# A change to a kernel

A Trainium2 kernel in Tile for eight cores. Each change is traced through the code before it is run; then its result is given, and at the end why.

## The inputs

From the reference program:

~~~python
kernel_name = 'mk_conv_seq_d2_conv_nchw128_r2_b4e403'
~~~

The reference program's inputs, by name, type and shape, before any split over the cores:

~~~text
x: bfloat16 [16, 64, 64, 64]
L0_conv_w1: bfloat16 [64, 64, 3, 3]
L0_conv_b1: bfloat16 [64]
L0_conv_w2: bfloat16 [64, 64, 3, 3]
L0_conv_b2: bfloat16 [64]
L1_conv_qkv_w: bfloat16 [192, 64]
L1_conv_o1_w: bfloat16 [64, 64]
L1_conv_o2_w: bfloat16 [64, 64]
L1_conv_kln_w: bfloat16 [8, 1, 8]
L1_conv_kln_b: bfloat16 [8, 1, 8]
L1_conv_vln_w: bfloat16 [8, 1, 8]
L1_conv_vln_b: bfloat16 [8, 1, 8]
~~~

## The kernel

This version passes the check below.

~~~python
import numpy as np
from concourse import mybir, bass
from concourse.libnrt import PhysicalAddress, get_dma_mask_from_physical, logical_to_physical_core_id
ACTF = mybir.ActivationFunctionType
ALU = mybir.AluOpType
AX = mybir.AxisListType
BF = mybir.dt.bfloat16
F32 = mybir.dt.float32
ENG = mybir.EngineType
def input_shard_spec():
    return {"x": (("core_a", "core_b", "hbm"), None, None, None)}
def kernel(tc, ins, outs):
    nc = tc.nc
    out = outs[0]
    x = ins["x"]
    N = 4096
    eye = np.eye(128, dtype=np.float32)
    idx = np.arange(128)
    same = (idx[:, None] // 8 == idx[None, :] // 8).astype(np.float32)
    centre = eye - same / 8.0
    hm = (idx[:, None] % 64 // 8 == np.arange(8)[None, :]).astype(np.float32)
    mats = nc.inline_tensor(np.concatenate([eye, centre], axis=1).astype(np.float32))
    msk = nc.inline_tensor(np.concatenate([same[:, :64] / N, same[:, :64], hm], axis=1).astype(np.float32))
    with (
        tc.sbuf_pool(name="sb", bufs=1) as sb,
        tc.sbuf_pool(name="wk", bufs=2) as wk,
        tc.psum_pool(name="pcv", bufs=4) as pcv,
        tc.psum_pool(name="pkv", bufs=3) as pkv,
        tc.psum_pool(name="prs", bufs=1) as prs,
    ):
        wn = sb.tile([128, 576], BF, name="wn")
        nc.sync.dma_start(out=wn[0:64, :], in_=ins["L0_conv_w1"].rearrange("o i a b -> o (i a b)"))
        nc.scalar.dma_start(out=wn[64:128, :], in_=ins["L0_conv_w2"].rearrange("o i a b -> o (i a b)"))
        mat = sb.tile([128, 2, 128], BF, name="mat")
        nc.gpsimd.dma_start(out=mat[:], in_=mats[:].rearrange("p (a f) -> p a f", a=2))
        xs = [sb.tile([128, 32, 64], BF, name=f"xs{i}") for i in range(2)]
        for h in range(2):
            eng = nc.sync if h == 0 else nc.scalar
            eng.dma_start(out=xs[0][64 * h:64 * h + 64], in_=x[0][:, 32 * h:32 * h + 32, :])
        for h in range(2):
            nc.sync.dma_start(out=xs[1][64 * h:64 * h + 64], in_=x[1][:, 32 * h:32 * h + 32, :])
        bias_h = sb.tile([128, 2], BF, name="bias_h")
        for h in range(2):
            nc.sync.dma_start(out=bias_h[64 * h:64 * h + 64, 0:1], in_=ins["L0_conv_b1"].rearrange("(a b) -> a b", b=1))
            nc.sync.dma_start(out=bias_h[64 * h:64 * h + 64, 1:2], in_=ins["L0_conv_b2"].rearrange("(a b) -> a b", b=1))
        mk = sb.tile([128, 136], F32, name="mk")
        nc.gpsimd.dma_start(out=mk[:], in_=msk[:])
        qkvw = ins["L1_conv_qkv_w"].rearrange("(h t d) i -> t h d i", t=3, d=8)
        wvk = sb.tile([128, 2, 64], BF, name="wvk")
        lm = sb.tile([128, 2, 64], BF, name="lm")
        on2 = sb.tile([64, 2, 64], BF, name="on2")
        for d in range(2):
            nc.gpsimd.dma_start(out=wvk[0:64, d, :], in_=qkvw[2])
            nc.gpsimd.dma_start(out=wvk[64:128, d, :], in_=qkvw[1])
            nc.gpsimd.dma_start(out=lm[0:64, d, :], in_=ins["L1_conv_o1_w"][:, :])
            nc.gpsimd.dma_start(out=lm[64:128, d, :], in_=qkvw[0])
            nc.gpsimd.dma_start(out=on2[:, d, :], in_=ins["L1_conv_o2_w"][:, :])
        kb = sb.tile([64, 2, 64], BF, name="kb")
        for j, n in enumerate(("L1_conv_kln_w", "L1_conv_kln_b")):
            src = ins[n].rearrange("h a d -> a (h d)").broadcast_to((64, 64))
            nc.gpsimd.dma_start(out=kb[:, j, :], in_=src)
        colh = sb.tile([128, 2], BF, name="colh")
        for j, s in enumerate(("w", "b")):
            nc.gpsimd.dma_start(out=colh[0:64, j:j + 1], in_=ins[f"L1_conv_vln_{s}"].rearrange("h a d -> (h d) a"))
            nc.gpsimd.dma_start(out=colh[64:128, j:j + 1], in_=ins[f"L1_conv_kln_{s}"].rearrange("h a d -> (h d) a"))
        XT = [sb.tile([128, 34, 66], BF, name=f"XT{i}") for i in range(2)]
        T = [sb.tile([128, 66, 34], BF, name=f"T{i}") for i in range(2)]
        XF = [sb.tile([128, 32, 64], BF, name=f"XF{i}") for i in range(2)]
        OA = [sb.tile([128, 2048], BF, name=f"OA{i}") for i in range(2)]
        stage = [sb.tile([128, 8, 2048], BF, name=f"stage{i}") for i in range(2)]
        for i in range(2):
            nc.gpsimd.memset(XT[i][:], 0.0)
            nc.gpsimd.memset(T[i][:], 0.0)
        MT = [sb.tile([128, 128], BF, name=f"MT{i}") for i in range(2)]
        o2bd = sb.tile([128, 128], BF, name="o2bd")
        for t in (*MT, o2bd):
            nc.gpsimd.memset(t[:], 0.0)
        rh = [sb.tile([128, 64], BF, name=f"rh{i}") for i in range(2)]
        ident = mat[:, 0, :]
        centre_t = mat[:, 1, :]
        wr = sb.tile([128, 9, 2, 64], BF, name="wr")
        wnv = wn[:].rearrange("p (i t) -> p t i", t=9)
        nc.vector.tensor_copy(wr[:, :, 0, :], wnv)
        nc.scalar.copy(wr[:, :, 1, :], wnv)
        W1 = sb.tile([128, 9, 64], BF, name="W1")
        W2 = sb.tile([128, 9, 64], BF, name="W2")
        bias = sb.tile([128, 2], F32, name="bias")
        nc.vector.tensor_copy(bias[:, 0:1], bias_h[:, 0:1])
        nc.vector.tensor_scalar(bias[:, 1:2], bias_h[:, 1:2], 1.0 / 3.0, None, op0=ALU.mult)
        for a, b in ((0, 5), (5, 9)):
            pw = pkv.tile([128, 5, 128], BF, name="pw", tag="kv")
            for t in range(a, b):
                nc.tensor.transpose(pw[:, t - a, :], wr[:, t, :, :].rearrange("p a b -> p (a b)"), ident)
            nc.scalar.copy(W1[:, a:b, :], pw[:, 0:b - a, 0:64])
            nc.vector.tensor_scalar(W2[:, a:b, :], pw[:, 0:b - a, 64:128], 1.0 / 3.0, None, op0=ALU.mult)
        for i in range(2):
            nc.vector.tensor_copy(XT[i][:, 1:33, 1:65], xs[i][:])
            nc.vector.tensor_copy(XT[i][0:64, 33, 1:65], xs[i][64:128, 0, :])
            nc.vector.tensor_copy(XT[i][64:128, 0, 1:65], xs[i][0:64, 31, :])
        b1 = bias[:, 0:1]
        b2 = bias[:, 1:2]
        def conv1_round(i, k):
            ps = [pcv.tile([128, 16, 32], F32, name="ps", tag="cv") for _ in range(2)]
            for t in range(9):
                dy, dx = divmod(t, 3)
                for r in range(2):
                    for c in range(2):
                        nc.tensor.matmul(
                            ps[r][64 * c:64 * c + 64],
                            W1[64 * r:64 * r + 64, t, :],
                            XT[i][64 * r:64 * r + 64, 16 * k + dy:16 * k + dy + 16, 32 * c + dx:32 * c + dx + 32],
                            start=(t == 0), stop=(t == 8),
                        )
            for r in range(2):
                lo = 32 * r + 16 * k + 1
                for o, s, cs, ci, co in (
                    (0, 0, 128, slice(0, 32), slice(1, 33)),
                    (0, 64, 64, slice(0, 1), slice(33, 34)),
                    (64, 0, 64, slice(31, 32), slice(0, 1)),
                ):
                    dst = T[i][o:o + cs, lo:lo + 16, co]
                    src = ps[r][s:s + cs, :, ci]
                    if r == 0:
                        nc.scalar.activation(dst, src, ACTF.Relu, bias=b1[s:s + cs], scale=1.0)
                    else:
                        nc.vector.tensor_scalar(dst, src, b1[s:s + cs], 0.0, op0=ALU.add, op1=ALU.max)
        def conv2_round(i, k, last):
            ps = [pcv.tile([128, 16, 32], F32, name="ps", tag="cv") for _ in range(2)]
            for t in range(9):
                dy, dx = divmod(t, 3)
                for r in range(2):
                    for c in range(2):
                        lo = 32 * c + 16 * k + dy
                        nc.tensor.matmul(
                            ps[r][64 * c:64 * c + 64],
                            W2[64 * r:64 * r + 64, t, :],
                            T[i][64 * r:64 * r + 64, lo:lo + 16, dx:dx + 32],
                            start=(t == 0), stop=(t == 8),
                        )
            lo = 16 * k + 1
            for r in range(2):
                cs = slice(32 * r + 1, 32 * r + 33)
                xv = XT[i][:, lo:lo + 16, cs]
                nc.vector.scalar_tensor_tensor(out=xv, in0=ps[r][:], scalar=b2, in1=xv, op0=ALU.add, op1=ALU.add)
                if last:
                    nc.vector.tensor_scalar(XF[i][:, 16 * k:16 * k + 16, 32 * r:32 * r + 32], xv, 0.0, None, op0=ALU.max)
            if not last:
                if k == 0:
                    nc.vector.tensor_copy(XT[i][0:64, 33, 1:65], XT[i][64:128, 1, 1:65])
                else:
                    nc.vector.tensor_copy(XT[i][64:128, 0, 1:65], XT[i][0:64, 32, 1:65])
        def conv_round(i, n):
            conv, k = divmod(n, 2)
            if conv % 2 == 0:
                conv1_round(i, k)
            else:
                conv2_round(i, k, conv == 5)
        WVK = sb.tile([128, 128], BF, name="WVK")
        O1T = sb.tile([64, 64], BF, name="O1T")
        Q = sb.tile([128, 64], F32, name="Q")
        WW = sb.tile([64, 64], F32, name="WW")
        BK = sb.tile([64, 64], F32, name="BK")
        col = sb.tile([128, 3], F32, name="col")
        bvm = sb.tile([64, 64], BF, name="bvm")
        def l1_setup():
            p = prs.tile([128, 128], F32, name="p_wvk", tag="rs")
            nc.tensor.matmul(p[:], wvk[:].rearrange("p a b -> p (a b)"), centre_t, start=True, stop=True)
            nc.scalar.copy(WVK[:], p[:])
            p = prs.tile([128, 64], F32, name="p_o2", tag="rs")
            nc.tensor.matmul(p[:], on2[:].rearrange("p a b -> p (a b)"), ident[0:64, 0:64], start=True, stop=True)
            nc.scalar.copy(o2bd[0:64, 0:64], p[0:64, :])
            nc.scalar.copy(o2bd[64:128, 64:128], p[64:128, :])
            p = prs.tile([64, 64], F32, name="p_o1", tag="rs")
            nc.tensor.matmul(p[:], lm[0:64, 0, :], ident[0:64, 0:64], start=True, stop=True)
            nc.scalar.copy(O1T[:], p[:])
            nc.vector.tensor_copy(col[:, 0:2], colh[:])
            nc.vector.tensor_scalar(col[:, 2:3], col[:, 0:1], 1.0 / N, None, op0=ALU.mult)
            nc.vector.scalar_tensor_tensor(out=WW[:], in0=kb[:, 0, :], scalar=col[0:64, 0:1], in1=mk[0:64, 0:64], op0=ALU.mult, op1=ALU.mult)
            nc.vector.scalar_tensor_tensor(out=BK[:], in0=kb[:, 1, :], scalar=col[0:64, 0:1], in1=mk[0:64, 0:64], op0=ALU.mult, op1=ALU.mult)
            nc.vector.tensor_scalar(bvm[:], mk[0:64, 64:128], col[0:64, 1:2], None, op0=ALU.mult)
            p = prs.tile([128, 64], F32, name="p_q", tag="rs")
            nc.tensor.matmul(p[64:128, :], bvm[:], O1T[:], start=True, stop=True)
            nc.scalar.copy(Q[64:128, :], p[64:128, :])
            for i in range(2):
                nc.vector.tensor_copy(rh[i][0:64, :], ident[0:64, 0:64])
        S = {}
        MV = {}
        def kv_round(i, k):
            s_t = wk.tile([128, 16, 128], BF, name="s_t", tag="s_t")
            mv = wk.tile([128, 16, 80], BF, name="mv", tag="mv")
            ss = wk.tile([128, 16, 16], F32, name="ss", tag="ss")
            S[i, k], MV[i, k] = s_t, mv
            xf = XF[i][:].rearrange("p a b -> p (a b)")
            for g in range(2):
                ps = [pkv.tile([128, 4, 128], F32, name="pk", tag="kv") for _ in range(2)]
                for s in range(4):
                    for r in range(2):
                        for c in range(2):
                            m = 16 * k + 8 * g + 2 * s + c
                            nc.tensor.matmul(
                                ps[r][64 * c:64 * c + 64, s, :],
                                xf[64 * r:64 * r + 64, 64 * m:64 * m + 64],
                                WVK[64 * r:64 * r + 64, :],
                                start=True, stop=True,
                            )
                for r in range(2):
                    a = 8 * g + 4 * r
                    sq = wk.tile([128, 4, 128], BF, name="sq", tag="sq")
                    nc.scalar.copy(s_t[:, a:a + 4, :], ps[r][:])
                    nc.vector.tensor_tensor(sq[:], s_t[:, a:a + 4, :], s_t[:, a:a + 4, :], op=ALU.mult)
                    nc.vector.tensor_reduce(ss[:, a:a + 4, :], sq[:].rearrange("p g (h d) -> p g h d", d=8), axis=AX.X, op=ALU.add)
            sd = wk.tile([128, 16, 16], F32, name="sd", tag="sd")
            nc.scalar.activation(sd[:], ss[:], ACTF.Sqrt, scale=1.0 / 7.0)
            nc.vector.tensor_scalar(sd[:], sd[:], 1e-5, None, op0=ALU.add)
            with nc.allow_low_precision(reason="bf16 operands for matmul"):
                nc.vector.reciprocal(mv[:, :, 64:80], sd[:])
            rr = wk.tile([128, 16, 8], BF, name="rr", tag="rr")
            nc.vector.tensor_tensor(rr[:], mv[:, :, 64:72], mv[:, :, 72:80], op=ALU.mult)
            nc.vector.tensor_tensor(
                mv[:, :, 0:64].rearrange("p g (h d) -> p g h d", d=8),
                s_t[:, :, 64:128].rearrange("p g (h d) -> p g h d", d=8),
                rr[:].rearrange("p g (h o) -> p g h o", o=1).broadcast_to((128, 16, 8, 8)),
                op=ALU.mult,
            )
        R = {}
        def r_round(i, k):
            if k == 0:
                R[i] = prs.tile([128, 80], F32, name="R", tag="rs")
            for g in range(16):
                nc.tensor.matmul(R[i][:], S[i, k][:, g, :], MV[i, k][:, g, :], start=(k == 0 and g == 0), stop=(k == 1 and g == 15))
        def mix(i):
            Rt = R[i]
            t1 = wk.tile([64, 64], F32, name="t1", tag="t1")
            sv = wk.tile([128, 2], F32, name="sv", tag="sv")
            j8 = wk.tile([128, 8], F32, name="j8", tag="j8")
            kvt = wk.tile([64, 64], BF, name="kvt", tag="kvt")
            nc.vector.scalar_tensor_tensor(out=j8[0:64], in0=Rt[0:64, 64:72], scalar=1.0, in1=mk[0:64, 128:136], op0=ALU.mult, op1=ALU.mult, accum_out=sv[0:64, 0:1])
            nc.vector.scalar_tensor_tensor(out=j8[64:128], in0=Rt[64:128, 72:80], scalar=col[64:128, 2:3], in1=mk[64:128, 128:136], op0=ALU.mult, op1=ALU.mult, accum_out=sv[64:128, 0:1])
            nc.vector.tensor_tensor(t1[:], Rt[0:64, 0:64], WW[:], op=ALU.mult)
            nc.vector.scalar_tensor_tensor(out=kvt[:], in0=BK[:], scalar=sv[0:64, 0:1], in1=t1[:], op0=ALU.mult, op1=ALU.add)
            nc.vector.tensor_tensor(sv[64:128, 1:2], sv[64:128, 0:1], col[64:128, 1:2], op=ALU.add)
            G = prs.tile([128, 64], F32, name="G", tag="rs")
            nc.tensor.matmul(G[64:128, :], kvt[:], O1T[:], start=True, stop=True)
            nc.vector.scalar_tensor_tensor(out=rh[i][64:128, :], in0=Q[64:128, :], scalar=sv[64:128, 1:2], in1=G[64:128, :], op0=ALU.mult, op1=ALU.add)
            Mp = prs.tile([128, 64], F32, name="Mp", tag="rs")
            nc.tensor.matmul(Mp[:], lm[:].rearrange("p a b -> p (a b)"), rh[i][:], start=True, stop=True)
            nc.vector.tensor_copy(MT[i][0:64, 0:64], Mp[0:64, :])
            nc.scalar.copy(MT[i][64:128, 64:128], Mp[64:128, :])
        def u_chunks(i, qs):
            xf = XF[i][:].rearrange("p a b -> p (a b)")
            gs = {}
            for q in qs:
                p = pkv.tile([128, 512], F32, name="pu", tag="kv")
                nc.tensor.matmul(p[:], MT[i][:], xf[:, 512 * q:512 * q + 512], start=True, stop=True)
                g1 = wk.tile([128, 512], BF, name="g1", tag="g1")
                nc.scalar.activation(g1[:], p[:], ACTF.Gelu)
                gs[q] = g1
            for q in qs:
                p = pkv.tile([128, 512], F32, name="pu2", tag="kv")
                nc.tensor.matmul(p[:], ident, xf[:, 512 * q:512 * q + 512], start=True, stop=False)
                nc.tensor.matmul(p[:], o2bd[:], gs[q][:], start=False, stop=True)
                nc.scalar.activation(OA[i][:, 512 * q:512 * q + 512], p[:], ACTF.Gelu)
        def ship(cc, i, pc):
            lo, n = 1024 * pc, 1024
            order = (1, 2, 4, 5, 6, 3, 7)
            for arm in tc.SwitchCoreId([ENG.Pool, ENG.SP], n=128):
                rank = arm.logical % 8
                root_l = arm.logical - rank
                def phys(r):
                    return logical_to_physical_core_id(root_l + r, arm.pa.node_id, trn_type="TRN2")
                root = phys(0)
                rpa = PhysicalAddress.from_phys(root, node_id=arm.pa.node_id)
                base = 7 * (2 * i + pc)
                if rank == 0:
                    cc.wait_entry_barrier(synchronizes=[stage[i][:, 0, lo:lo + n]])
                    def put(img, src):
                        d = out[img].rearrange("c (a h) w -> a c (h w)", a=2)
                        nc.sync.dma_start(out=d[:, :, lo:lo + n], in_=src)
                    put(i, OA[i][:, lo:lo + n])
                    for r in order:
                        cnt = bin(get_dma_mask_from_physical(phys(r), root)).count("1")
                        cc.wait_inc(cc.sems[base + r - 1], cnt, acquire=[stage[i][:, r, lo:lo + n]])
                        put(2 * r + i, stage[i][:, r, lo:lo + n])
                else:
                    mask = get_dma_mask_from_physical(arm.pa.phys, root)
                    cc.remote_dma(stage[i][:, rank, lo:lo + n], OA[i][:, lo:lo + n], remote_sem=cc.sems[base + rank - 1],
                                  pid=rpa.pnc, routing_id=rpa.rid, dma_engine_mask=mask)
        with tc.collective(replica_groups=[list(range(8))], shared_outs=[stage[0][:], stage[1][:]], sems=28) as cc:
            with tc.manual_schedule(engines={ENG.PE}):
                for g in range(6):
                    conv_round(0, 2 * g)
                    conv_round(0, 2 * g + 1)
                    if g == 0:
                        l1_setup()
                    conv_round(1, g)
                kv_round(0, 0)
                kv_round(0, 1)
                conv_round(1, 6)
                r_round(0, 0)
                r_round(0, 1)
                conv_round(1, 7)
                mix(0)
                conv_round(1, 8)
                u_chunks(0, (0, 1))
                ship(cc, 0, 0)
                conv_round(1, 9)
                u_chunks(0, (2, 3))
                ship(cc, 0, 1)
                conv_round(1, 10)
                conv_round(1, 11)
                kv_round(1, 0)
                kv_round(1, 1)
                r_round(1, 0)
                r_round(1, 1)
                mix(1)
                u_chunks(1, (0, 1))
                ship(cc, 1, 0)
                u_chunks(1, (2, 3))
                ship(cc, 1, 1)
~~~

## The check

Each version is built for the chip and then run in the instruction-level simulator with its race detector on. The run must end, and the outputs must be finite and agree with the reference within bounds. A version can fail by a data race, a semaphore race, a deadlock, NaN or inf, wrong values, a read of memory that it has not written, or a refusal by the build. The simulator fills memory that was never written with NaN and refuses most reads of bytes that still belong to an earlier tile. Tile gives a tile its slot at its first write; tiles of one tag take their slots in the order in which the code first writes them, while other ready work may be reordered; a deadlock over slots is found when the kernel is built.

## Change 1, to the kernel above

~~~diff
--- before.py
+++ after.py
@@ -1,5 +1,6 @@
 import numpy as np
 from concourse import mybir, bass
+from concourse.masks import make_identity
 from concourse.libnrt import PhysicalAddress, get_dma_mask_from_physical, logical_to_physical_core_id
 ACTF = mybir.ActivationFunctionType
 ALU = mybir.AluOpType
@@ -14,12 +15,12 @@
     out = outs[0]
     x = ins["x"]
     N = 4096
+    idx = np.arange(128)
     eye = np.eye(128, dtype=np.float32)
-    idx = np.arange(128)
     same = (idx[:, None] // 8 == idx[None, :] // 8).astype(np.float32)
-    centre = eye - same / 8.0
     hm = (idx[:, None] % 64 // 8 == np.arange(8)[None, :]).astype(np.float32)
-    mats = nc.inline_tensor(np.concatenate([eye, centre], axis=1).astype(np.float32))
+    gones = (idx[:, None] // 8 == np.arange(16)[None, :]).astype(np.float32)
+    mats = nc.inline_tensor(np.concatenate([eye - same / 8.0, gones], axis=1).astype(np.float32))
     msk = nc.inline_tensor(np.concatenate([same[:, :64] / N, same[:, :64], hm], axis=1).astype(np.float32))
     with (
         tc.sbuf_pool(name="sb", bufs=1) as sb,
@@ -28,33 +29,38 @@
         tc.psum_pool(name="pkv", bufs=3) as pkv,
         tc.psum_pool(name="prs", bufs=1) as prs,
     ):
+        zz = sb.tile([128, 512], BF, name="zz")
+        nc.vector.memset(zz[:], 0.0)
+        ident = sb.tile([128, 128], BF, name="ident")
+        make_identity(nc, ident[:])
+        ident = ident[:]
         wn = sb.tile([128, 576], BF, name="wn")
+        xs = [sb.tile([128, 34, 64], BF, name=f"xs{i}") for i in range(2)]
         nc.sync.dma_start(out=wn[0:64, :], in_=ins["L0_conv_w1"].rearrange("o i a b -> o (i a b)"))
         nc.scalar.dma_start(out=wn[64:128, :], in_=ins["L0_conv_w2"].rearrange("o i a b -> o (i a b)"))
-        mat = sb.tile([128, 2, 128], BF, name="mat")
-        nc.gpsimd.dma_start(out=mat[:], in_=mats[:].rearrange("p (a f) -> p a f", a=2))
-        xs = [sb.tile([128, 32, 64], BF, name=f"xs{i}") for i in range(2)]
-        for h in range(2):
-            eng = nc.sync if h == 0 else nc.scalar
-            eng.dma_start(out=xs[0][64 * h:64 * h + 64], in_=x[0][:, 32 * h:32 * h + 32, :])
-        for h in range(2):
-            nc.sync.dma_start(out=xs[1][64 * h:64 * h + 64], in_=x[1][:, 32 * h:32 * h + 32, :])
+        nc.sync.dma_start(out=xs[0][0:64, 1:18, :], in_=x[0][:, 0:17, :])
+        nc.scalar.dma_start(out=xs[0][64:128, 0:18, :], in_=x[0][:, 31:49, :])
+        nc.sync.dma_start(out=xs[0][0:64, 18:34, :], in_=x[0][:, 17:33, :])
+        nc.sync.dma_start(out=xs[0][64:128, 18:33, :], in_=x[0][:, 49:64, :])
+        nc.sync.dma_start(out=xs[1][0:64, 1:34, :], in_=x[1][:, 0:33, :])
+        nc.sync.dma_start(out=xs[1][64:128, 0:33, :], in_=x[1][:, 31:64, :])
         bias_h = sb.tile([128, 2], BF, name="bias_h")
         for h in range(2):
-            nc.sync.dma_start(out=bias_h[64 * h:64 * h + 64, 0:1], in_=ins["L0_conv_b1"].rearrange("(a b) -> a b", b=1))
-            nc.sync.dma_start(out=bias_h[64 * h:64 * h + 64, 1:2], in_=ins["L0_conv_b2"].rearrange("(a b) -> a b", b=1))
+            for j in range(2):
+                nc.gpsimd.dma_start(out=bias_h[64 * h:64 * h + 64, j:j + 1], in_=ins[f"L0_conv_b{j + 1}"].rearrange("(a b) -> a b", b=1))
+        mat = sb.tile([128, 144], BF, name="mat")
+        nc.gpsimd.dma_start(out=mat[:], in_=mats[:])
         mk = sb.tile([128, 136], F32, name="mk")
         nc.gpsimd.dma_start(out=mk[:], in_=msk[:])
         qkvw = ins["L1_conv_qkv_w"].rearrange("(h t d) i -> t h d i", t=3, d=8)
         wvk = sb.tile([128, 2, 64], BF, name="wvk")
         lm = sb.tile([128, 2, 64], BF, name="lm")
         on2 = sb.tile([64, 2, 64], BF, name="on2")
-        for d in range(2):
-            nc.gpsimd.dma_start(out=wvk[0:64, d, :], in_=qkvw[2])
-            nc.gpsimd.dma_start(out=wvk[64:128, d, :], in_=qkvw[1])
-            nc.gpsimd.dma_start(out=lm[0:64, d, :], in_=ins["L1_conv_o1_w"][:, :])
-            nc.gpsimd.dma_start(out=lm[64:128, d, :], in_=qkvw[0])
-            nc.gpsimd.dma_start(out=on2[:, d, :], in_=ins["L1_conv_o2_w"][:, :])
+        nc.gpsimd.dma_start(out=wvk[0:64, 0, :], in_=qkvw[2])
+        nc.gpsimd.dma_start(out=wvk[64:128, 0, :], in_=qkvw[1])
+        nc.gpsimd.dma_start(out=lm[0:64, 0, :], in_=ins["L1_conv_o1_w"][:, :])
+        nc.gpsimd.dma_start(out=lm[64:128, 0, :], in_=qkvw[0])
+        nc.gpsimd.dma_start(out=on2[:, 0, :], in_=ins["L1_conv_o2_w"][:, :])
         kb = sb.tile([64, 2, 64], BF, name="kb")
         for j, n in enumerate(("L1_conv_kln_w", "L1_conv_kln_b")):
             src = ins[n].rearrange("h a d -> a (h d)").broadcast_to((64, 64))
@@ -65,38 +71,46 @@
             nc.gpsimd.dma_start(out=colh[64:128, j:j + 1], in_=ins[f"L1_conv_kln_{s}"].rearrange("h a d -> (h d) a"))
         XT = [sb.tile([128, 34, 66], BF, name=f"XT{i}") for i in range(2)]
         T = [sb.tile([128, 66, 34], BF, name=f"T{i}") for i in range(2)]
-        XF = [sb.tile([128, 32, 64], BF, name=f"XF{i}") for i in range(2)]
-        OA = [sb.tile([128, 2048], BF, name=f"OA{i}") for i in range(2)]
+        XF = [sb.tile([128, 4, 512], BF, name=f"XF{i}") for i in range(2)]
+        OA = [sb.tile([128, 32, 64], BF, name=f"OA{i}") for i in range(2)]
         stage = [sb.tile([128, 8, 2048], BF, name=f"stage{i}") for i in range(2)]
         for i in range(2):
-            nc.gpsimd.memset(XT[i][:], 0.0)
-            nc.gpsimd.memset(T[i][:], 0.0)
+            nc.vector.memset(xs[i][0:64, 0:1, :], 0.0)
+            nc.vector.memset(xs[i][64:128, 33:34, :], 0.0)
+            for j in (0, 65):
+                nc.vector.memset(XT[i][:, :, j:j + 1], 0.0)
+                nc.vector.memset(T[i][:, j:j + 1, :], 0.0)
+            nc.vector.memset(T[i][0:64, :, 0:1], 0.0)
+            nc.vector.memset(T[i][64:128, :, 33:34], 0.0)
         MT = [sb.tile([128, 128], BF, name=f"MT{i}") for i in range(2)]
         o2bd = sb.tile([128, 128], BF, name="o2bd")
         for t in (*MT, o2bd):
             nc.gpsimd.memset(t[:], 0.0)
         rh = [sb.tile([128, 64], BF, name=f"rh{i}") for i in range(2)]
-        ident = mat[:, 0, :]
-        centre_t = mat[:, 1, :]
-        wr = sb.tile([128, 9, 2, 64], BF, name="wr")
+        centre_t = mat[:, 0:128]
+        gones_t = mat[:, 128:144]
         wnv = wn[:].rearrange("p (i t) -> p t i", t=9)
-        nc.vector.tensor_copy(wr[:, :, 0, :], wnv)
-        nc.scalar.copy(wr[:, :, 1, :], wnv)
         W1 = sb.tile([128, 9, 64], BF, name="W1")
         W2 = sb.tile([128, 9, 64], BF, name="W2")
         bias = sb.tile([128, 2], F32, name="bias")
         nc.vector.tensor_copy(bias[:, 0:1], bias_h[:, 0:1])
         nc.vector.tensor_scalar(bias[:, 1:2], bias_h[:, 1:2], 1.0 / 3.0, None, op0=ALU.mult)
-        for a, b in ((0, 5), (5, 9)):
-            pw = pkv.tile([128, 5, 128], BF, name="pw", tag="kv")
-            for t in range(a, b):
-                nc.tensor.transpose(pw[:, t - a, :], wr[:, t, :, :].rearrange("p a b -> p (a b)"), ident)
-            nc.scalar.copy(W1[:, a:b, :], pw[:, 0:b - a, 0:64])
-            nc.vector.tensor_scalar(W2[:, a:b, :], pw[:, 0:b - a, 64:128], 1.0 / 3.0, None, op0=ALU.mult)
-        for i in range(2):
-            nc.vector.tensor_copy(XT[i][:, 1:33, 1:65], xs[i][:])
-            nc.vector.tensor_copy(XT[i][0:64, 33, 1:65], xs[i][64:128, 0, :])
-            nc.vector.tensor_copy(XT[i][64:128, 0, 1:65], xs[i][0:64, 31, :])
+        def weights():
+            pz = pkv.tile([128, 512], F32, name="pz", tag="kv")
+            for _ in range(6):
+                nc.tensor.matmul(pz[:], zz[:, 0:128], zz[:], start=True, stop=True)
+            for a, b in ((0, 5), (5, 9)):
+                pw = pkv.tile([128, 5, 128], BF, name="pw", tag="kv")
+                for t in range(a, b):
+                    src = wnv[:, t:t + 1, :].broadcast_to((128, 2, 64))
+                    nc.tensor.transpose(pw[:, t - a, :], src, ident)
+                nc.scalar.copy(W1[:, a:b, :], pw[:, 0:b - a, 0:64])
+                nc.vector.tensor_scalar(W2[:, a:b, :], pw[:, 0:b - a, 64:128], 1.0 / 3.0, None, op0=ALU.mult)
+        nc.vector.tensor_copy(XT[0][:, 0:18, 1:65], xs[0][:, 0:18, :])
+        nc.vector.tensor_copy(XT[0][:, 18:34, 1:65], xs[0][:, 18:34, :])
+        nc.vector.tensor_copy(XT[1][:, :, 1:65], xs[1][:])
+        for t in (wvk, lm, on2):
+            nc.vector.tensor_copy(t[:, 1, :], t[:, 0, :])
         b1 = bias[:, 0:1]
         b2 = bias[:, 1:2]
         def conv1_round(i, k):
@@ -143,7 +157,7 @@
                 xv = XT[i][:, lo:lo + 16, cs]
                 nc.vector.scalar_tensor_tensor(out=xv, in0=ps[r][:], scalar=b2, in1=xv, op0=ALU.add, op1=ALU.add)
                 if last:
-                    nc.vector.tensor_scalar(XF[i][:, 16 * k:16 * k + 16, 32 * r:32 * r + 32], xv, 0.0, None, op0=ALU.max)
+                    nc.vector.tensor_scalar(XF[i][:, 2 * k + r, :].rearrange("p (a b) -> p a b", b=32), xv, 0.0, None, op0=ALU.max)
             if not last:
                 if k == 0:
                     nc.vector.tensor_copy(XT[i][0:64, 33, 1:65], XT[i][64:128, 1, 1:65])
@@ -185,49 +199,61 @@
                 nc.vector.tensor_copy(rh[i][0:64, :], ident[0:64, 0:64])
         S = {}
         MV = {}
-        def kv_round(i, k):
-            s_t = wk.tile([128, 16, 128], BF, name="s_t", tag="s_t")
-            mv = wk.tile([128, 16, 80], BF, name="mv", tag="mv")
-            ss = wk.tile([128, 16, 16], F32, name="ss", tag="ss")
-            S[i, k], MV[i, k] = s_t, mv
-            xf = XF[i][:].rearrange("p a b -> p (a b)")
-            for g in range(2):
-                ps = [pkv.tile([128, 4, 128], F32, name="pk", tag="kv") for _ in range(2)]
-                for s in range(4):
-                    for r in range(2):
-                        for c in range(2):
-                            m = 16 * k + 8 * g + 2 * s + c
-                            nc.tensor.matmul(
-                                ps[r][64 * c:64 * c + 64, s, :],
-                                xf[64 * r:64 * r + 64, 64 * m:64 * m + 64],
-                                WVK[64 * r:64 * r + 64, :],
-                                start=True, stop=True,
-                            )
-                for r in range(2):
-                    a = 8 * g + 4 * r
+        def kv_chunk(i, q, tail):
+            s_t = wk.tile([128, 8, 128], BF, name="s_t", tag="s_t", bufs=4)
+            mv = wk.tile([128, 8, 80], BF, name="mv", tag="mv", bufs=4)
+            S[i, q], MV[i, q] = s_t, mv
+            xf = XF[i][:, q, :]
+            sd = wk.tile([128, 8, 16], F32, name="sd", tag="sd")
+            if tail:
+                cm = [pcv.tile([128, 512], F32, name="cm", tag="cv") for _ in range(2)]
+                for h in range(2):
+                    for c in range(2):
+                        nc.tensor.matmul(cm[h][64 * c:64 * c + 64, :], WVK[64 * h:64 * h + 64, 64 * c:64 * c + 64], xf[64 * h:64 * h + 64, :], start=True, stop=True)
+            ps = [pkv.tile([128, 4, 128], F32, name="pk", tag="kv") for _ in range(2)]
+            for s in range(4):
+                for h in range(2):
+                    for c in range(2):
+                        m = 2 * s + c
+                        nc.tensor.matmul(ps[h][64 * c:64 * c + 64, s, :], xf[64 * h:64 * h + 64, 64 * m:64 * m + 64], WVK[64 * h:64 * h + 64, :], start=True, stop=True)
+            if tail:
+                sq = [wk.tile([128, 512], BF, name="sqc", tag="sqc", bufs=4) for _ in range(2)]
+                for h in range(2):
+                    nc.scalar.activation(sq[h][:], cm[h][:], ACTF.Square)
+                for h in range(2):
+                    nc.vector.tensor_copy(s_t[:, 4 * h:4 * h + 4, :], ps[h][:])
+                ssp = pkv.tile([128, 8, 16], F32, name="ssp", tag="kv")
+                for h in range(2):
+                    for s in range(4):
+                        nc.tensor.matmul(ssp[:, 4 * h + s, :], sq[h][:, 128 * s:128 * s + 128], gones_t, start=True, stop=True)
+                nc.scalar.activation(sd[:], ssp[:], ACTF.Sqrt, scale=1.0 / 7.0)
+            else:
+                ss = wk.tile([128, 8, 16], F32, name="ss", tag="ss")
+                for h in range(2):
                     sq = wk.tile([128, 4, 128], BF, name="sq", tag="sq")
-                    nc.scalar.copy(s_t[:, a:a + 4, :], ps[r][:])
-                    nc.vector.tensor_tensor(sq[:], s_t[:, a:a + 4, :], s_t[:, a:a + 4, :], op=ALU.mult)
-                    nc.vector.tensor_reduce(ss[:, a:a + 4, :], sq[:].rearrange("p g (h d) -> p g h d", d=8), axis=AX.X, op=ALU.add)
-            sd = wk.tile([128, 16, 16], F32, name="sd", tag="sd")
-            nc.scalar.activation(sd[:], ss[:], ACTF.Sqrt, scale=1.0 / 7.0)
+                    nc.scalar.copy(s_t[:, 4 * h:4 * h + 4, :], ps[h][:])
+                    nc.scalar.activation(sq[:], ps[h][:], ACTF.Square)
+                    nc.vector.tensor_reduce(ss[:, 4 * h:4 * h + 4, :], sq[:].rearrange("p g (h d) -> p g h d", d=8), axis=AX.X, op=ALU.add)
+                nc.scalar.activation(sd[:], ss[:], ACTF.Sqrt, scale=1.0 / 7.0)
             nc.vector.tensor_scalar(sd[:], sd[:], 1e-5, None, op0=ALU.add)
-            with nc.allow_low_precision(reason="bf16 operands for matmul"):
-                nc.vector.reciprocal(mv[:, :, 64:80], sd[:])
-            rr = wk.tile([128, 16, 8], BF, name="rr", tag="rr")
-            nc.vector.tensor_tensor(rr[:], mv[:, :, 64:72], mv[:, :, 72:80], op=ALU.mult)
+            pr = wk.tile([128, 8, 8], F32, name="pr", tag="pr")
+            nc.vector.tensor_tensor(pr[:], sd[:, :, 0:8], sd[:, :, 8:16], op=ALU.mult)
+            rr = wk.tile([128, 8, 8], F32, name="rr", tag="rr")
+            nc.vector.reciprocal(rr[:], pr[:])
             nc.vector.tensor_tensor(
                 mv[:, :, 0:64].rearrange("p g (h d) -> p g h d", d=8),
                 s_t[:, :, 64:128].rearrange("p g (h d) -> p g h d", d=8),
-                rr[:].rearrange("p g (h o) -> p g h o", o=1).broadcast_to((128, 16, 8, 8)),
+                rr[:].rearrange("p g (h o) -> p g h o", o=1).broadcast_to((128, 8, 8, 8)),
                 op=ALU.mult,
             )
+            nc.vector.tensor_tensor(mv[:, :, 64:72], rr[:], sd[:, :, 8:16], op=ALU.mult)
+            nc.vector.tensor_tensor(mv[:, :, 72:80], rr[:], sd[:, :, 0:8], op=ALU.mult)
         R = {}
-        def r_round(i, k):
-            if k == 0:
+        def r_chunk(i, q):
+            if q == 0:
                 R[i] = prs.tile([128, 80], F32, name="R", tag="rs")
-            for g in range(16):
-                nc.tensor.matmul(R[i][:], S[i, k][:, g, :], MV[i, k][:, g, :], start=(k == 0 and g == 0), stop=(k == 1 and g == 15))
+            for g in range(8):
+                nc.tensor.matmul(R[i][:], S[i, q][:, g, :], MV[i, q][:, g, :], start=(q == 0 and g == 0), stop=(q == 3 and g == 7))
         def mix(i):
             Rt = R[i]
             t1 = wk.tile([64, 64], F32, name="t1", tag="t1")
@@ -247,21 +273,22 @@
             nc.vector.tensor_copy(MT[i][0:64, 0:64], Mp[0:64, :])
             nc.scalar.copy(MT[i][64:128, 64:128], Mp[64:128, :])
         def u_chunks(i, qs):
-            xf = XF[i][:].rearrange("p a b -> p (a b)")
             gs = {}
             for q in qs:
                 p = pkv.tile([128, 512], F32, name="pu", tag="kv")
-                nc.tensor.matmul(p[:], MT[i][:], xf[:, 512 * q:512 * q + 512], start=True, stop=True)
+                nc.tensor.matmul(p[:], MT[i][:], XF[i][:, q, :], start=True, stop=True)
                 g1 = wk.tile([128, 512], BF, name="g1", tag="g1")
                 nc.scalar.activation(g1[:], p[:], ACTF.Gelu)
                 gs[q] = g1
             for q in qs:
                 p = pkv.tile([128, 512], F32, name="pu2", tag="kv")
-                nc.tensor.matmul(p[:], ident, xf[:, 512 * q:512 * q + 512], start=True, stop=False)
+                nc.tensor.matmul(p[:], ident, XF[i][:, q, :], start=True, stop=False)
                 nc.tensor.matmul(p[:], o2bd[:], gs[q][:], start=False, stop=True)
-                nc.scalar.activation(OA[i][:, 512 * q:512 * q + 512], p[:], ACTF.Gelu)
+                k, r = divmod(q, 2)
+                nc.scalar.activation(OA[i][:, 16 * k:16 * k + 16, 32 * r:32 * r + 32], p[:].rearrange("p (a b) -> p a b", b=32), ACTF.Gelu)
         def ship(cc, i, pc):
             lo, n = 1024 * pc, 1024
+            oa = OA[i][:, 16 * pc:16 * pc + 16, :].rearrange("p a b -> p (a b)")
             order = (1, 2, 4, 5, 6, 3, 7)
             for arm in tc.SwitchCoreId([ENG.Pool, ENG.SP], n=128):
                 rank = arm.logical % 8
@@ -276,42 +303,49 @@
                     def put(img, src):
                         d = out[img].rearrange("c (a h) w -> a c (h w)", a=2)
                         nc.sync.dma_start(out=d[:, :, lo:lo + n], in_=src)
-                    put(i, OA[i][:, lo:lo + n])
+                    put(i, oa)
                     for r in order:
                         cnt = bin(get_dma_mask_from_physical(phys(r), root)).count("1")
                         cc.wait_inc(cc.sems[base + r - 1], cnt, acquire=[stage[i][:, r, lo:lo + n]])
                         put(2 * r + i, stage[i][:, r, lo:lo + n])
                 else:
                     mask = get_dma_mask_from_physical(arm.pa.phys, root)
-                    cc.remote_dma(stage[i][:, rank, lo:lo + n], OA[i][:, lo:lo + n], remote_sem=cc.sems[base + rank - 1],
+                    cc.remote_dma(stage[i][:, rank, lo:lo + n], oa, remote_sem=cc.sems[base + rank - 1],
                                   pid=rpa.pnc, routing_id=rpa.rid, dma_engine_mask=mask)
         with tc.collective(replica_groups=[list(range(8))], shared_outs=[stage[0][:], stage[1][:]], sems=28) as cc:
             with tc.manual_schedule(engines={ENG.PE}):
+                weights()
                 for g in range(6):
                     conv_round(0, 2 * g)
                     conv_round(0, 2 * g + 1)
-                    if g == 0:
+                    if g == 1:
                         l1_setup()
                     conv_round(1, g)
-                kv_round(0, 0)
-                kv_round(0, 1)
                 conv_round(1, 6)
-                r_round(0, 0)
-                r_round(0, 1)
+                kv_chunk(0, 0, False)
+                kv_chunk(0, 1, False)
                 conv_round(1, 7)
+                kv_chunk(0, 2, False)
+                kv_chunk(0, 3, False)
+                conv_round(1, 8)
+                for q in range(4):
+                    r_chunk(0, q)
+                conv_round(1, 9)
                 mix(0)
-                conv_round(1, 8)
                 u_chunks(0, (0, 1))
                 ship(cc, 0, 0)
-                conv_round(1, 9)
+                conv_round(1, 10)
                 u_chunks(0, (2, 3))
                 ship(cc, 0, 1)
-                conv_round(1, 10)
                 conv_round(1, 11)
-                kv_round(1, 0)
-                kv_round(1, 1)
-                r_round(1, 0)
-                r_round(1, 1)
+                kv_chunk(1, 0, True)
+                kv_chunk(1, 1, True)
+                kv_chunk(1, 2, True)
+                r_chunk(1, 0)
+                r_chunk(1, 1)
+                kv_chunk(1, 3, True)
+                r_chunk(1, 2)
+                r_chunk(1, 3)
                 mix(1)
                 u_chunks(1, (0, 1))
                 ship(cc, 1, 0)
~~~

### Trace

1. Hunks in order. Imports: `make_identity`. Constants: `mats` becomes [128,144], holding `eye - same / 8.0` and `gones`. Loads: new `zz`, a built `ident`, `xs` grown to 34 rows, `bias_h` moved to the Pool queue, single-copy `wvk`/`lm`/`on2`. Layouts: `XF` [128,4,512], `OA` [128,32,64], border memsets on VectorE. Weights: `weights()` with `pz`, and broadcast sources for the transposes. `kv_chunk`/`r_chunk` replace the rounds, with `cm` on tag `cv`, `ssp` on tag `kv`, and `bufs=4` for some `wk` tags. `u_chunks`, `ship` and the schedule follow.

2. Are all 34 rows of `xs` written, with the right image rows? Lower half: index j holds image row j-1. `[0:64, 1:18]` takes rows 0..16 and `18:34` takes 17..32; index 0 is a memset. Upper half: index j holds row 31+j. `0:18` takes 31..48, `18:33` takes 49..63, and index 33 is a memset. For `xs[1]`, `1:34` takes 0..32 and `0:33` takes 31..63. The old halo copies wrote row 32 to lower index 33 and row 31 to upper index 0, and the new rows agree. `nc.vector.tensor_copy(XT[1][:, :, 1:65], xs[1][:])` closes it, together with the two copies of image 0.

3. The full memsets of `XT` and `T` are gone; is any byte left as NaN? `XT` columns 1..64 of all 34 rows come from `xs`, and columns 0 and 65 from the loop over `(0, 65)`. `T` rows 0 and 65 are memset in full width. In rows 1..64, conv1 fills columns 1..32 of both halves, column 33 of partitions 0:64 (source 64:128, `ci` 0:1) and column 0 of partitions 64:128. The remaining column 0 below and column 33 above are the two last memsets. With r and k in {0,1}, `lo` is 1, 17, 33, 49, so rows 1..64 are all covered. Nothing unwritten is read.

4. `ident`: is it written before the transposes, under the same name? `make_identity(nc, ident[:])` writes the tile and the name is then bound to its AP, so `ident[0:64, 0:64]` still slices. The helper's body is not printed. `centre_t = mat[:, 0:128]` and `gones_t = mat[:, 128:144]` match the concatenation of 128 and 16 columns; the cast to bf16 goes through the Pool queue, where the Trainium skill's DMA page puts casting DMAs.

5. Transpose operand: `src = wnv[:, t:t+1, :].broadcast_to((128, 2, 64))`. Its steps are 0 over the pair and 9 elements over i, giving 128 columns per partition. Dim 0 remains the partition row. The result in `pw` has rows (copy, i) and columns o, exactly what `wr` gave. The output slot has 128 contiguous bf16 elements at byte 256*(t-a), an even aligned run, so the two-slot transpose write is harmless. Would the builder object to a three-dimensional source against a two-dimensional output? No printed line decides this; it remains a residual risk. Reads stop at `0:b - a`, so the unwritten fifth slot of the second `pw` is not touched.

6. `pz`: six matmuls with `start=True` write one 2 KiB bank and nobody reads it. `zz` is memset first. It takes one `kv` slot, the two `pw` tiles take the others, and it is released after its own writes. No wait depends on a reader.

7. `XF` order. conv2 writes `XF[i][:, 2 * k + r, :]` with b=32, so chunk q holds rows 16k..16k+15 and columns 32r..32r+31, and `xv` is [128,16,32]. `u_chunks` consumes chunk q and writes `OA` with `k, r = divmod(q, 2)` to the same rows and columns. q=0 and 1 fill rows 0..15, and `ship` with pc=0 sends rows 0..15; q=2 and 3 fill 16..31 for pc=1. The flattened `oa` is 1024 contiguous elements, equal to the old slice.

8. Non-tail `kv_chunk`: m=2s+c runs 0..7, so `64 * m` ends at 512. Row tiles h go to separate tiles `ps[h]`, satisfying the PSUM page's warning that different row tiles must not write one bank together; column tiles c differ in quadrants. Every matmul starts fresh with no accumulation, so clearing written-bits costs nothing. Both readers, copy and Square, are on ScalarE.

9. Tail: does the channel-major square sum line up with the pixel-major data? `cm[h][64c:64c+64]` holds 64 channels (c=0 v, c=1 k) over 512 pixels. `ssp[:, 4h+s, :]` contracts `sq[h][:, 128s:128s+128]` with `gones_t`; output partition p is pixel 128s+p. `ps[h][64c+p', s]` is pixel 64(2s+c)+p' = 128s+64c+p'. These are equal. Groups 0..7 are v and 8..15 are k, as in the reduce. `cm` also keeps one bank per row tile.

10. Reciprocals: `rr` = 1/(sdv*sdk) in F32. Then `mv[:, :, 64:72]` = rr*sdk = 1/sdv and 72:80 is 1/sdk, the old order. The epsilon keeps sd at least 1e-5, so the product is at least 1e-10 and finite in F32. The removed low-precision block guarded a bf16 reciprocal, and this one writes F32. The broadcast `(128, 8, 8, 8)` fits `mv[:, :, 0:64]`.

11. Slots. `s_t` and `mv` have four slots: the four image-0 chunks fill them before `r_chunk(0, 0..3)`, and none waits for a later read. Image 1 reuses them after those reads. With the pool's two, that order would have stalled; `bufs=4` on the tile prevents it, if the call accepts it as written. Tail `kv` use per chunk is ps0, ps1, ssp: three slots. `ssp` needs only Square of `cm`, already issued on PE. The next chunk's `ps` waits for VectorE copies that depend on earlier matmuls only. `cm` takes two of four `cv` slots, and chunk 2's wait is for Squares of chunk 0. `sqc` has four slots for two per chunk.

12. `prs` has one slot: the l1 tiles, then R[0] through `mix(0)`, G, Mp, then R[1]. R's last readers precede G's first write and need no later `prs` tile. `kv_chunk(1, 3)` between R[1] matmuls writes other banks, so the accumulation opened by `q == 0 and g == 0` survives until q=3, g=7.

13. `wvk`, `lm` and `on2` second copies are written by `tensor_copy(t[:, 1, :], t[:, 0, :])` before `l1_setup` reads them, on 64 or 128 matching partitions. The semaphore numbering in `ship` (base 7*(2i+pc), at most 27 of 28) is untouched.

14. Weighing: no value, slot or ordering fault emerges. The riskiest new access is the tail's `ssp` norm path, closed by `m = 2 * s + c` matching the 128-column slices; the remaining doubt is a builder refusal of the broadcast transpose source. The forecast is a pass.

Verdict before the run: it passes the check (chance of passing: 83 in 100).

### Result

The version was refused by the build.

~~~text
AssertionError: matmul: the stationary operand (lhsT) lowers to [[576, 128], [0, 2], [9, 64]], which must be a [K, M] pattern with exactly one free dimension (got 3 dims including the partition dim); slice or rearrange lhsT so its free dims merge (the compiler back end: "RHS AP can only have one free dimension")
~~~

## Trying a fix

Step 5 left this doubt open. The stationary operand is `src`: `[576, 128]` is the row of `wn`, `[0, 2]` the broadcast, `[9, 64]` the tap stride; 0 and 9 cannot merge. Two 64-column transposes of `wnv[:, t, :]`, one per output half, supply both copies without restoring `wr`.

~~~diff
--- before.py
+++ after.py
@@ -103,6 +103,6 @@
                 pw = pkv.tile([128, 5, 128], BF, name="pw", tag="kv")
                 for t in range(a, b):
-                    src = wnv[:, t:t + 1, :].broadcast_to((128, 2, 64))
-                    nc.tensor.transpose(pw[:, t - a, :], src, ident)
+                    for c in range(2):
+                        nc.tensor.transpose(pw[64 * c:64 * c + 64, t - a, :], wnv[:, t, :], ident)
                 nc.scalar.copy(W1[:, a:b, :], pw[:, 0:b - a, 0:64])
                 nc.vector.tensor_scalar(W2[:, a:b, :], pw[:, 0:b - a, 64:128], 1.0 / 3.0, None, op0=ALU.mult)
~~~

Each stationary operand is now `[[576, 128], [9, 64]]`, with one free dimension, and each output is [64, 128] at partition 0 or 64, so `W1` and `W2` read the same values as before. The count rises from 9 transposes to 18, without new tiles. Remaining risks are a transpose whose output starts at partition 64, and a later build fault in the tail or in `bufs=4` that the refusal hid. A pass is likely. Chance of passing: 83 in 100.

The patched version passed the check.

The run confirms that the builder accepts a 64-column source at step 9, that transposes may write partitions 0 and 64 here, and that the values agree; nothing was run on a chip. The patch cures the fault and keeps `wr` out. It gives up the single 128-column transpose per tap, issuing 18 instead of 9. The tail's norm path and `bufs=4` passed with the whole, not tested alone.

## Why change 1 failed

The rule comes from the message: a matmul's stationary operand must be a [K, M] pattern with exactly one free dimension, and a transpose hands its source in as that operand. Two free dimensions, each of count above 1, fold into one only if the outer step equals the inner count times the inner step. Before the change `wr` stored both copies side by side, so its slice flattened to 128 adjacent elements.

On a chip. The build refuses this version, so no program exists and nothing reaches a chip.

The trace in hindsight. Step 5 reached the right line and wrote the steps correctly: "0 over the pair and 9 elements over i, giving 128 columns per partition". It then asked whether a three-dimensional source suits "a two-dimensional output", and left that as a residual risk which step 14 outweighed. The point to test was whether the source folds into one free dimension: that needs an outer step of 64 * 9 = 576, and it is 0.

The kernel before the change offered a contrast in `wr[:, t, :, :].rearrange("p a b -> p (a b)")`; the stationary `wvk[:].rearrange("p a b -> p (a b)")` is flattened in the same way and stays legal. Step 5's "exactly what `wr` gave" is true of the values in `pw`, of which it speaks; it does not test the operand's pattern, which had changed. The patched version gets those values from one legal source per tap, transposed twice.

Step 11's remark that with two slots the order "would have stalled" was not run, but the code bears it out: the copies into `s_t` of chunk 2 would wait for `r_chunk(0, 0)`, which follows `kv_chunk(0, 3)` on the fixed PE order, and that chunk needs `kv` slots which those copies must first release.

To carry over. When the view that feeds a TensorE transpose or a stationary operand changes, write out its [step, count] pairs and check that the free dimensions merge into one; a broadcast of step 0 and count above 1 outside a dimension of nonzero step and count above 1 does not merge.
